# A change to a kernel

A Trainium2 kernel in raw Bass. Each change is traced through the code before it is run; then its result is given, and at the end why.

## The inputs

From the reference program:

~~~python
kernel_name = 'mk_perceiver_d1_seqx_r2_d7e19f'
~~~

The reference program's inputs, by name, type and shape:

~~~text
x: float32 [64, 32, 2048]
ctx_4096: float32 [64, 257, 2048]
L0_attn_Wq: float32 [2048, 64, 32]
L0_attn_bq: float32 [64, 32]
L0_attn_Wk: float32 [2048, 64, 1]
L0_attn_bk: float32 [64, 1]
L0_attn_Wv: float32 [2048, 64, 1]
L0_attn_bv: float32 [64, 1]
L0_ffn_weight_q3: int32 [131072, 32]
L0_ffn_weight_ranges: float16 [131072, 2]
L0_ffn_bias: float16 [2048]
~~~

## The kernel

This version passes the check below. Parts that the changes do not touch are left out, as marked.

~~~python
from contextlib import ExitStack
import concourse.bass as bass
from concourse import mybir
F32 = mybir.dt.float32
F16 = mybir.dt.float16
BF16 = mybir.dt.bfloat16
I32 = mybir.dt.int32
NS = 4
LEVELS = 7.0
ALU = mybir.AluOpType
ACT = mybir.ActivationFunctionType
AX = mybir.AxisListType
P = 128
EPS = 1e-5
LO = 2048.0
class Shared:
    def __init__(self, xa, x2, last, row_slots, xb, w_low_last, prod, w_high_last, keysT, w_high_2, xn1T, step_of, least_of, rng,
                 qkv, top, den, num, rden, o, q_rows, ranges, rng_loaded, rows_loaded, range_step, ranges_ready,
                 scaled, w_ready):
        self.xa, self.x2 = xa, x2
        self.last, self.row_slots = last, row_slots
        self.xb, self.w_low_last = xb, w_low_last
        self.prod, self.w_high_last = prod, w_high_last
        self.keysT, self.w_high_2 = keysT, w_high_2
        self.xn1T, self.step_of, self.least_of, self.rng = xn1T, step_of, least_of, rng
        self.qkv, self.top, self.den, self.num, self.rden, self.o = qkv, top, den, num, rden, o
        self.q_rows, self.ranges = q_rows, ranges
        self.rng_loaded, self.rows_loaded = rng_loaded, rows_loaded
        self.range_step, self.ranges_ready = range_step, ranges_ready
        self.scaled, self.w_ready = scaled, w_ready
def wait(eng, sem, value):
    if isinstance(value, int) and value <= 0:
        return
    eng.wait_ge(sem, value)
def pass_by(eng, passed):
    eng.sem_inc(passed, 1)
def at(eng, value):
    return value if isinstance(value, int) else eng.snap(value)
def late(i, turns):
    return not isinstance(i, int) or i >= turns
def chain(eng, sem, base):
    state = [0]
    def link(instruction):
        state[0] += 1
        instruction.then_inc(sem, 1)
        eng.wait_ge(sem, base + state[0])
    return link
def build(nc, x, ctx_kv, Wq, bq, Wk, bk, Wv, bv, q3, ranges, bias, out):
    B, Q, D = x.shape
    K = ctx_kv.shape[1]
    DH, H = Wq.shape[1], Wq.shape[2]
    NB = P // Q
    NT = B // NB
    DC = D // P
    KC = K // P
    DB = D // 512
    CPB = 512 // P
    NW = 3 * DH
    GROUP = q3.shape[1]
    G = D // GROUP
    assert K == KC * P + 1 and D == DH * H and NT % 2 == 0
    x_tok = x.rearrange("b q d -> (b q) d")
    out_tok = out.rearrange("b q d -> (b q) d")
    x2_dram = nc.dram_tensor("x2_scratch", (B * Q, D), F32).ap()
    with ExitStack() as ctx:
        def sb(name, shape, dt):
            return ctx.enter_context(nc.sbuf_tensor(name, shape, dt))
        def sem(name):
            return ctx.enter_context(nc.semaphore(name))
        ident = sb("ident", [P, P], F32)
        consts = sb("consts", [P, len(NORM_CONSTS)], F32)
        consts_ready = sem("consts_ready")
        OT = D // P
        xa = sb("xa", [P, 2, D], F32)
        last = sb("last", [P, 2, D], F32)
        xb = sb("xb", [P, 2, D], F32)
        prod = sb("prod", [P, 2 * D], F32)
        xn1T = sb("xn1T", [P, DC, P], F32)
        keysT = sb("keysT", [P, 2 * D], F32)
        steps = xn1T[:].rearrange("p c n -> p (c n)")
        shared = Shared(
            xa=xa, x2=xa,
            last=last, row_slots=[last[:, n, :] for n in range(2)] + [keysT[:, n * D:(n + 1) * D] for n in range(2)],
            xb=xb, w_low_last=xb[:].rearrange("p a d -> p (a d)").bitcast(F16)
                               .rearrange("p (c n) -> p c n", n=512),
            prod=prod[:].rearrange("p (s q k) -> p s q k", s=NS, k=DH),
            w_high_last=prod[:].bitcast(F16).rearrange("p (c n) -> p c n", n=512),
            keysT=keysT[:], w_high_2=keysT[:].bitcast(F16).rearrange("p (c n) -> p c n", n=512),
            xn1T=xn1T,
            step_of=steps[:, 0:OT * G].rearrange("p (t g) -> p t g", g=G),
            least_of=steps[:, OT * G:2 * OT * G].rearrange("p (t g) -> p t g", g=G),
            rng=xa[:, 0, :].bitcast(F16)[:, 0:OT * G * 2].rearrange("p (t g r) -> p t g r", g=G, r=2),
            qkv=sb("qkv", [P, 2, 3 * DH], F32),
            top=sb("top", [P, 2, DH], F32),
            den=sb("den", [P, DH], F32),
            num=sb("num", [P, DH], F32),
            rden=sb("rden", [P, DH], F32),
            o=sb("o", [P, DH], F32),
            q_rows=q3.rearrange("(t p g) r -> t p (g r)", p=P, g=G),
            ranges=ranges.rearrange("(t p g) r -> p t g r", p=P, g=G),
            rng_loaded=sem("rng_loaded"),
            rows_loaded=[sem(f"rows_loaded{n}") for n in range(4)],
            range_step=sem("range_step"),
            ranges_ready=sem("ranges_ready"),
            scaled=sem("scaled"),
            w_ready=sem("w_ready"))
        attention(nc, ident, consts, consts_ready, x_tok, ctx_kv, Wq, bq, Wk, bk, Wv, bv, x2_dram, shared,
                  NT, NB, Q, D, DC, KC, DB, CPB, DH, H, NW, GROUP, G)
        feed_forward(nc, ident, consts, x2_dram, bias, out_tok, shared, NT, D, DC, DB, CPB, DH, H, GROUP, G)
EARLY_ROWS = 8
def row_slot(t):
    return t % 4 if t < EARLY_ROWS else t % 2
def rows_landed(t):
    return 16 * (t // 4 + 1 if t < EARLY_ROWS else (t - EARLY_ROWS) // 2 + EARLY_ROWS // 4 + 1)
def scale_rows(nc, dve, w, t, GROUP, G):
    rows = w.row_slots[row_slot(t)]
    dve.wait_ge(w.rows_loaded[row_slot(t)], rows_landed(t))
    nc.vector.tensor_tensor(rows.rearrange("p (g r) -> p g r", r=GROUP),
                            rows.bitcast(I32).rearrange("p (g r) -> p g r", r=GROUP),
                            w.step_of[:, t, :].unsqueeze(2).broadcast_to((P, G, GROUP)),
                            ALU.mult).then_inc(w.scaled, 1)
def add_least(nc, pool, w, t, GROUP, G):
    pool.wait_ge(w.scaled, t + 1)
    rows = w.row_slots[row_slot(t)].rearrange("p (g r) -> p g r", r=GROUP)
    nc.gpsimd.tensor_tensor(rows, rows, w.least_of[:, t, :].unsqueeze(2).broadcast_to((P, G, GROUP)),
                            ALU.add).then_inc(w.w_ready, 1)
def norm_factors(nc, pool, link, stats, factors, consts):
    v, y, a, r, nb = (factors[:, n:n + 1] for n in range(5))
    minus_half, eps, three_halves, minus_one = (consts[:, n:n + 1] for n in range(4))
    link(nc.gpsimd.tensor_tensor(v, stats[:, 1:2], eps, ALU.add))
    link(nc.gpsimd.tensor_tensor(y, v, minus_half, ALU.pow))
    link(nc.gpsimd.tensor_tensor(a, y, y, ALU.mult))
    link(nc.gpsimd.tensor_tensor(a, a, v, ALU.mult))
    link(nc.gpsimd.tensor_tensor(a, a, minus_half, ALU.mult))
    link(nc.gpsimd.tensor_tensor(a, a, three_halves, ALU.add))
    link(nc.gpsimd.tensor_tensor(r, y, a, ALU.mult))
    link(nc.gpsimd.tensor_tensor(a, stats[:, 0:1], r, ALU.mult))
    return nc.gpsimd.tensor_tensor(nb, a, minus_one, ALU.mult)
NORM_LINKS = 8
NORM_CONSTS = (-0.5, EPS, 1.5, -1.0)
CONSTS_READY = 6
def attention(nc, ident, consts, consts_ready, x_tok, ctx_kv, Wq, bq, Wk, bk, Wv, bv, x2_dram, shared,
              NT, NB, Q, D, DC, KC, DB, CPB, DH, H, NW, GROUP, G):
    SCALE = float(DH) ** -0.5
    DS = DH // NS
    K0 = KC * P
    WRING = 4
    XN2_PAIR = 4
    PROJECT_AT = 8
    PV_ORDER = tuple(range(1, DB)) + (0,)
    EXP_AFTER = (1, 3, 5, 7)
    W_EARLY, W_HALF, W_MORE = 2, 4, 8
    with ExitStack() as ctx:
        def sb(name, shape, dt=F32):
            return ctx.enter_context(nc.sbuf_tensor(name, shape, dt))
        def psum(name, shape):
            return ctx.enter_context(nc.psum_tensor(name, shape, F32))
        def sem(name):
            return ctx.enter_context(nc.semaphore(name))
        xa, xb, xn1T, last, prod = shared.xa, shared.xb, shared.xn1T, shared.last, shared.prod
        qkv, top, den, num, rden, o = shared.qkv, shared.top, shared.den, shared.num, shared.rden, shared.o
        keys = sb("keys", [P, DB + 1, NB, KC, 512])
        xn = sb("xn", [P, D])
        xn2T = sb("xn2T", [P, DC, P])
        keysT = shared.keysT.rearrange("p (r b k) -> p r b k", b=NB, k=K0)
        wqkv = sb("wqkv", [P, DC, NW])
        bias_qkv = sb("bias_qkv", [P, NW])
        wstage = ([prod[:, 2 * h:2 * h + 2].rearrange("p s q k -> p (s q k)") for h in range(2)]
                  + [keys[:, 0, 2 * h:2 * h + 2].rearrange("p b c n -> p (b c n)") for h in range(2)])
        junk = sb("junk", [P, D], BF16)
        probs = sb("probs", [P, K0])
        probsT = sb("probsT", [P, KC, P])
        bn1 = sb("bn1", [P, DB, 6])
        bn2 = sb("bn2", [P, DB, 6])
        mv1 = sb("mv1", [P, 2])
        mv2 = sb("mv2", [P, 2])
        nf1 = sb("nf1", [P, 5])
        nf2 = sb("nf2", [P, 5])
        s_last = sb("s_last", [P, 2])
        row = sb("row", [P, 8])
        kext = sb("kext", [P, 2])
        qlow = sb("qlow", [P, DH])
        bank = [psum(f"bank{n}", [P, 512]) for n in range(4)]
        scores = psum("scores", [P, 512])
        pvb = [psum(f"pv{n}", [P, 512]) for n in range(2)]
        qkv_sums = psum("qkv_sums", [P, 512])
        x_loaded = [sem(f"x_loaded{n}") for n in range(2)]
        last_loaded = [sem(f"last_loaded{n}") for n in range(2)]
        keys_loaded = [sem(f"keys_loaded{n}") for n in range(DB + 1)]
        w_loaded = [sem(f"w_loaded{n}") for n in range(WRING)]
        small_loaded = sem("small_loaded")
        wkv_loaded = sem("wkv_loaded")
        w_summed = sem("w_summed")
        bank_full = [sem(f"bank_full{n}") for n in range(4)]
        bank_emptied = [sem(f"bank_emptied{n}") for n in range(4)]
        chunk_scored = sem("chunk_scored")
        qkv_done = sem("qkv_done")
        qkv_read = sem("qkv_read")
        probsT_done = sem("probsT_done")
        probsT_read = sem("probsT_read")
        pv_filled = sem("pv_filled")
        pv_emptied = sem("pv_emptied")
        stats1_ready = sem("stats1_ready")
        stats2_ready = sem("stats2_ready")
        factors1_ready = sem("factors1_ready")
        factors2_ready = sem("factors2_ready")
        xn1_ready = sem("xn1_ready")
        xn2_ready = sem("xn2_ready")
        last_scored = sem("last_scored")
        negmax_ready = sem("negmax_ready")
        probs_ready = sem("probs_ready")
        residual_ready = sem("residual_ready")
        top_ready = sem("top_ready")
        prod_ready = sem("prod_ready")
        exp_ready = sem("exp_ready")
        den_ready = sem("den_ready")
        weighted_ready = sem("weighted_ready")
        num_ready = sem("num_ready")
        o_ready = sem("o_ready")
        x2_ready = sem("x2_ready")
        x2_stored = [sem(f"x2_stored{n}") for n in range(2)]
        softmax_step = sem("softmax_step")
        dve_passed = sem("dve_passed")
        sp_passed = sem("sp_passed")
        top_step = sem("top_step")
        ext_step = sem("ext_step")
        bn1_step = sem("bn1_step")
        bn2_step = sem("bn2_step")
        rden_step = sem("rden_step")
        bias_step = sem("bias_step")
        outer_step = sem("outer_step")
        norm1_step = sem("norm1_step")
        norm2_step = sem("norm2_step")
        def xn1_use(i):
            return 1 if isinstance(i, int) and i == 0 else i * 10
        def pair_use(i, j):
            if isinstance(i, int) and i == 0:
                return j + 2
            return i * 10 + (j + 1 if j < XN2_PAIR else j + 2)
        def xn2_use(i):
            return i * 10 + (XN2_PAIR + 1) if not isinstance(i, int) or i < NT else i * 10
        def tiles(eng, tile):
            tile(0, 0)
            tile(1, 1)
            with eng.Fori(1, NT // 2 - 1) as j:
                tile(j * 2, 0)
                tile(j * 2 + 1, 1)
            tile(NT - 2, 0)
            tile(NT - 1, 1)
        def landed(i, p):
            return i * 8 + (16 - 8 * p)
        def slot(d, p):
            return DB if d == 0 and p == 1 else d
        def keys_landed(i, p, d):
            return landed(i, p) * NB if d == 0 else (i + 1) * (16 * NB)
        block = ctx.enter_context(nc.Block())
        @block.sync
        def _(sp):
            def load_x(i, p, freed=0):
                row0 = at(sp, i * P)
                wait(sp, residual_ready, freed)
                sp.dma_start(xa[:, p, :], x_tok[bass.ds(row0, P), :]).then_inc(x_loaded[p], 16)
            def load_last(i, p):
                batch = [at(sp, i * NB + b) for b in range(NB)]
                wait(sp, residual_ready, i - 1)
                for b in range(NB):
                    sp.dma_start(last[b * Q:(b + 1) * Q, p, :],
                                 ctx_kv[bass.ds(batch[b], 1), K0, :].broadcast_to((Q, D))
                                 ).then_inc(last_loaded[p], 16)
            def load_block(i, p, d, batch):
                for b in range(NB):
                    sp.dma_start(keys[:, slot(d, p), b],
                                 ctx_kv[bass.ds(batch[b], 1), 0:K0, d * 512:(d + 1) * 512]
                                 .rearrange("a (c p) n -> p (a c) n", p=P)
                                 ).then_inc(keys_loaded[slot(d, p)], 16)
            def load_first(i, p):
                batch = [at(sp, i * NB + b) for b in range(NB)]
                wait(sp, pv_filled, i * DB - DB)
                pass_by(sp, sp_passed)
                load_block(i, p, 0, batch)
            def load_others(i, p):
                batch = [at(sp, i * NB + b) for b in range(NB)]
                for n, d in enumerate(PV_ORDER[:-1]):
                    wait(sp, pv_filled, i * DB + (n + 1 - DB))
                    pass_by(sp, sp_passed)
                    load_block(i, p, d, batch)
            def store_x2(m, p):
                row0 = at(sp, m * P)
                wait(sp, x2_ready, m + 1)
                sp.dma_start(x2_dram[bass.ds(row0, P), :], xb[:, p, :]).then_inc(x2_stored[p], 16)
            load_x(0, 0)
            load_first(0, 0)
            load_others(0, 0)
            load_last(0, 0)
            load_x(1, 1)
            load_last(1, 1)
            load_first(1, 1)
            def tile(i, p):
                if late(i, 2):
                    store_x2(i - 2, p)
                if not isinstance(i, int) or i + 1 < NT:
                    load_others(i + 1, 1 - p)
                if not isinstance(i, int) or i + 2 < NT:
                    load_x(i + 2, p, freed=i + 1)
                    load_last(i + 2, p)
                    if isinstance(i, int) and i == 0:
                        sp.wait_ge(w_summed, DC)
                    load_first(i + 2, p)
            tiles(sp, tile)
            sp.wait_ge(residual_ready, NT - 1)
            sp.dma_start(shared.rng, shared.ranges).then_inc(shared.rng_loaded, 16)
            sp.dma_start(last[:, 0, :].bitcast(I32), shared.q_rows[0]).then_inc(shared.rows_loaded[0], 16)
            sp.wait_ge(residual_ready, NT)
            sp.dma_start(last[:, 1, :].bitcast(I32), shared.q_rows[1]).then_inc(shared.rows_loaded[1], 16)
            sp.wait_ge(chunk_scored, NT * DC)
            for t in (2, 3):
                sp.dma_start(shared.row_slots[t].bitcast(I32), shared.q_rows[t]).then_inc(shared.rows_loaded[t], 16)
            for p in range(2):
                sp.wait_ge(x2_stored[p], 16 * (NT // 2 - 1))
        @block.tensor
        def _(pe):
            def turn(n, s, blocks):
                wait(pe, bank_emptied[s], n - 1)
                for j, block_in in enumerate(blocks):
                    mm = nc.tensor.transpose(bank[s][:, j * P:(j + 1) * P], block_in, ident[:])
                mm.then_inc(bank_full[s], 1)
            def turn_tokens(n, source):
                for u in range(4):
                    turn(n, u, [source[:, (4 * u + j) * P:(4 * u + j + 1) * P] for j in range(4)])
            def turn_chunk(i, p, c):
                block_slot = slot(c // CPB, p)
                if c % CPB == 0:
                    pe.wait_ge(keys_loaded[block_slot], keys_landed(i, p, c // CPB))
                for h in range(2):
                    turn(pair_use(i, c // 2), 2 * (c % 2) + h,
                         [keys[:, block_slot, 2 * h + b, kc, (c % CPB) * P:(c % CPB + 1) * P]
                          for b in range(2) for kc in range(KC)])
            def score_chunk(i, c):
                if c == 0:
                    wait(pe, probsT_read, i)
                if c % 4 == 0:
                    pe.wait_ge(bank_emptied[c // 4], xn1_use(i))
                for h in range(2):
                    pe.wait_ge(bank_emptied[2 * (c % 2) + h], pair_use(i, c // 2))
                for b in range(NB):
                    mm = nc.tensor.matmul(scores[b * Q:(b + 1) * Q, 0:K0], xn1T[:, c, b * Q:(b + 1) * Q],
                                          keysT[:, c % 4, b, :], start=(c == 0), stop=(c == DC - 1))
                mm.then_inc(chunk_scored, 1)
            def project(i):
                wait(pe, qkv_read, i - 1)
                for u in range(4):
                    pe.wait_ge(bank_emptied[u], xn2_use(i))
                for c in range(DC):
                    mm = nc.tensor.matmul(qkv_sums[:, 0:NW], xn2T[:, c, :], wqkv[:, c, :],
                                          start=(c == 0), stop=(c == DC - 1))
                mm.then_inc(qkv_done, 1)
            def turn_xn1(i):
                pe.wait_ge(xn1_ready, i + 1)
                turn_tokens(xn1_use(i), xn)
            def turn_ahead(i, p):
                turn_xn1(i)
                turn_chunk(i, p, 0)
                turn_chunk(i, p, 1)
# ... lines 364 to 406 left out
        def _(act):
            def empty(n, s, target):
                act.wait_ge(bank_full[s], n)
                nc.scalar.copy(target, bank[s][:]).then_inc(bank_emptied[s], 1)
            def empty_tokens(n, target):
                for u in range(4):
                    empty(n, u, target[:, 4 * u:4 * u + 4, :].rearrange("p c n -> p (c n)"))
            def exp_slice(m, s):
                act.wait_ge(prod_ready, m * NS + (s + 1))
                nc.scalar.activation(prod[:, s], prod[:, s], ACT.Exp, scale=SCALE).then_inc(exp_ready, 1)
            def empty_chunk(i, c):
                wait(act, chunk_scored, i * DC + (c - 3))
                for h in range(2):
                    empty(pair_use(i, c // 2), 2 * (c % 2) + h,
                          keysT[:, c % 4, 2 * h:2 * h + 2, :].rearrange("p b k -> p (b k)"))
            def tile(i, p):
                for c in range(DC):
                    if c >= 2:
                        empty_chunk(i, c)
                    if c == 2 * XN2_PAIR - 1 and late(i, 1):
                        empty_tokens(xn2_use(i), xn2T)
                    if c in EXP_AFTER and late(i, 2):
                        exp_slice(i - 2, EXP_AFTER.index(c))
                act.wait_ge(negmax_ready, i + 1)
                wait(act, probsT_done, i)
# ... lines 432 to 449 left out
        def _(dve):
            def stats1(i, p):
                dve.wait_ge(x_loaded[p], landed(i, p))
                wait(dve, factors1_ready, i)
                for d in range(DB):
                    nc.vector.bn_stats(bn1[:, d], xa[:, p, d * 512:(d + 1) * 512]).then_inc(bn1_step, 1)
                dve.wait_ge(bn1_step, (i + 1) * DB)
                pass_by(dve, dve_passed)
                nc.vector.bn_aggr(mv1[:], bn1[:].rearrange("p d s -> p (d s)")).then_inc(stats1_ready, 1)
            def normalise(i, factors_ready, xn_ready, target, source, factors):
                dve.wait_ge(factors_ready, i + 1)
                nc.vector.tensor_scalar(target, source, factors[:, 3:4], factors[:, 4:5], ALU.mult,
                                        ALU.add).then_inc(xn_ready, 1)
            def qkv_out(i, p):
                q, k = qkv[:, p, 0:DH], qkv[:, p, DH:2 * DH]
                dve.wait_ge(qkv_done, i)
                nc.vector.tensor_tensor(qkv[:, p], qkv_sums[:, 0:NW], bias_qkv[:], ALU.add).then_inc(qkv_read, 1)
                dve.wait_ge(qkv_read, i)
                nc.vector.tensor_reduce(kext[:, 0:1], k, AX.X, ALU.max).then_inc(ext_step, 1)
                nc.vector.tensor_reduce(kext[:, 1:2], k, AX.X, ALU.min).then_inc(ext_step, 1)
                dve.wait_ge(ext_step, i * 2)
                nc.vector.tensor_scalar(qlow[:], q, kext[:, 1:2], None, ALU.mult).then_inc(top_step, 1)
                dve.wait_ge(top_step, i)
                nc.vector.scalar_tensor_tensor(top[:, p], q, kext[:, 0:1], qlow[:],
                                               ALU.mult, ALU.max).then_inc(top_ready, 1)
            def sum_probs(m, s):
                dve.wait_ge(exp_ready, m * NS + (s + 1))
                nc.vector.tensor_reduce(den[:, s * DS:(s + 1) * DS], prod[:, s], AX.X,
                                        ALU.add).then_inc(den_ready, 1)
            def sum_weighted(m, s):
                dve.wait_ge(weighted_ready, m * NS + (s + 1))
                nc.vector.tensor_reduce(num[:, s * DS:(s + 1) * DS], prod[:, s], AX.X,
                                        ALU.add).then_inc(num_ready, 1)
            def finish_self(m):
                dve.wait_ge(den_ready, m * NS + NS)
                nc.vector.reciprocal(rden[:], den[:]).then_inc(rden_step, 1)
                dve.wait_ge(rden_step, m + 1)
                dve.wait_ge(num_ready, m * NS + NS)
                nc.vector.tensor_tensor(o[:], num[:], rden[:], ALU.mult).then_inc(o_ready, 1)
            def sum_heads(c):
                dve.wait_ge(w_loaded[c % WRING], 16 * (c // WRING + 1))
                nc.vector.tensor_reduce(wqkv[:, c, 0:DH],
                                        wstage[c % WRING].rearrange("p (d h) -> p d h", h=H),
                                        AX.X, ALU.add).then_inc(w_summed, 1)
            def score_last(i, p):
                dve.wait_ge(last_loaded[p], i * (8 * NB) + (16 - 8 * p) * NB)
                dve.wait_ge(xn1_ready, i + 1)
                nc.vector.tensor_tensor_reduce(out=junk[:], in0=xn[:], in1=last[:, p, :], scale=1.0,
                                               scalar=0.0, op0=ALU.mult, op1=ALU.add,
                                               accum_out=s_last[:, p:p + 1]).then_inc(last_scored, 1)
            def tile(i, p):
                link = chain(dve, softmax_step, i * 4)
                more = not isinstance(i, int) or i + 1 < NT
                if isinstance(i, int) and i == 1:
                    for c in range(W_EARLY):
                        sum_heads(c)
                if late(i, 2):
# ... lines 507 to 525 left out
                if isinstance(i, int) and i == 1:
                    for c in range(W_EARLY, W_HALF):
                        sum_heads(c)
                dve.wait_ge(chunk_scored, (i + 1) * DC)
# ... lines 530 to 542 left out
                if isinstance(i, int) and i == 1:
                    for c in range(W_HALF, W_MORE):
                        sum_heads(c)
                dve.wait_ge(residual_ready, i + 1)
# ... lines 547 to 557 left out
                if isinstance(i, int) and i == 1:
                    for c in range(W_MORE, DC):
                        sum_heads(c)
                if isinstance(i, int) and i == NT - 1:
# ... lines 562 to 592 left out
        def _(pool):
            def factors(i, step, mv, nf, stats_ready, factors_ready, xn_ready):
                link = chain(pool, step, i * NORM_LINKS)
                pool.wait_ge(stats_ready, i + 1)
                wait(pool, xn_ready, i)
                norm_factors(nc, pool, link, mv, nf, consts).then_inc(factors_ready, 1)
            def product(m, p, s):
                n = m * NS + (s + 1)
                S = prod[:, s]
                nc.gpsimd.tensor_tensor(S, qkv[:, p, s * DS:(s + 1) * DS].unsqueeze(2).broadcast_to((P, DS, DH)),
                                        qkv[:, p, DH:2 * DH].unsqueeze(1).broadcast_to((P, DS, DH)),
                                        ALU.mult).then_inc(outer_step, 1)
                pool.wait_ge(outer_step, n)
                nc.gpsimd.tensor_tensor(S, S, top[:, p, s * DS:(s + 1) * DS].unsqueeze(2)
                                        .broadcast_to((P, DS, DH)), ALU.subtract).then_inc(prod_ready, 1)
            def weigh(m, p, s):
                pool.wait_ge(den_ready, m * NS + (s + 1))
                S = prod[:, s]
                nc.gpsimd.tensor_tensor(S, S, qkv[:, p, 2 * DH:3 * DH].unsqueeze(1).broadcast_to((P, DS, DH)),
                                        ALU.mult).then_inc(weighted_ready, 1)
            def products(m, p, slices):
                pool.wait_ge(top_ready, m + 1)
                for s in slices:
                    product(m, p, s)
            def add_self(m, p):
                pool.wait_ge(o_ready, m + 1)
                rows = xb[:, p, :].rearrange("p (d h) -> p d h", h=H)
                nc.gpsimd.tensor_tensor(rows, rows,
                                        o[:].unsqueeze(2).broadcast_to((P, DH, H)),
                                        ALU.add).then_inc(x2_ready, 1)
            def tile(i, p):
                for s in range(NS):
                    weigh(i - 2, p, s)
                add_self(i - 2, p)
                if not isinstance(i, int) or i + 1 < NT:
                    factors(i + 1, norm1_step, mv1, nf1, stats1_ready, factors1_ready, xn1_ready)
                products(i - 1, 1 - p, range(NS))
                factors(i, norm2_step, mv2, nf2, stats2_ready, factors2_ready, xn2_ready)
# ... lines 631 to 642 left out
            def load_w(c):
                wait(pool, w_summed, c - WRING + 1)
                if c == 2:
                    pool.wait_ge(pv_filled, DB)
                pool.dma_start(wstage[c % WRING], Wq[c * P:(c + 1) * P].rearrange("p d h -> p (d h)")
                               ).then_inc(w_loaded[c % WRING], 16)
# ... lines 649 to 656 left out
            factors(0, norm2_step, mv2, nf2, stats2_ready, factors2_ready, xn2_ready)
            for c in range(2, W_HALF):
                load_w(c)
            factors(2, norm1_step, mv1, nf1, stats1_ready, factors1_ready, xn1_ready)
            for c in range(W_HALF, DC):
                load_w(c)
            factors(1, norm2_step, mv2, nf2, stats2_ready, factors2_ready, xn2_ready)
# ... lines 664 to 672 left out
def feed_forward(nc, ident, consts, x2_dram, bias, out_tok, shared, NT, D, DC, DB, CPB, DH, H, GROUP, G):
    SCALE = float(DH) ** -0.5
    DS = DH // NS
    SELF_ADDS = (5, 11)
    SELF_PRODUCTS = (5, 6, 7, 8)
    SELF_EXPS = (5, 6, 7, 8)
    SELF_SUMS = {5: (0,), 6: (1,), 7: (2,), 8: (3,), 10: (4, 5), 11: (6, 7)}
    SELF_WEIGHS = {9: (0, 1), 10: (2, 3)}
    SELF_FINISH = 11
    SELF_STORES = (7, 12)
    OT = D // P
    with ExitStack() as ctx:
        def sb(name, shape, dt=F32):
            return ctx.enter_context(nc.sbuf_tensor(name, shape, dt))
        def sem(name):
            return ctx.enter_context(nc.semaphore(name))
# ... lines 689 to 693 left out
        def x2(i, p):
            return shared.x2[:, p, :] if isinstance(i, int) and i < 2 else shared.last[:, p, :]
# ... lines 696 to 703 left out
        bank = [ctx.enter_context(nc.psum_tensor(f"turned{n}", [P, 512], F32)) for n in range(4)]
        y = [ctx.enter_context(nc.psum_tensor(f"y{n}", [P, 512], F32)) for n in range(DB)]
# ... lines 706 to 734 left out
        TPB = CPB
        def tiles(eng, tile):
            with eng.Fori(1, NT // 2 - 1) as j:
                tile(j * 2, 0)
                tile(j * 2 + 1, 1)
            tile(NT - 2, 0)
            tile(NT - 1, 1)
        def more(i):
            return not isinstance(i, int) or i + 1 < NT
        def landed(i, p):
            return i * 8 + (16 - 8 * p)
        def rows_use(t):
            return t + 1 if t < TPB else t + 3
        def rows_beside(d, p):
            t = TPB * (d + 1) + 2 * p
            if d == DB - 1:
                return (), ()
            if d == 0:
                return ((t - 1,), (t, t + 1)) if p == 1 else ((), (t,))
            return (t,), (t + 1,)
        def token_use(i):
            return TPB + 1 + i if isinstance(i, int) and i < 2 else i + (OT + 1)
# ... lines 757 to 759 left out
            def load_x2(i, p, freed=None):
                row0 = at(sp, i * P)
                if freed is not None:
                    sp.wait_ge(*freed)
                sp.dma_start(x2(i, p), x2_dram[bass.ds(row0, P), :]).then_inc(x2_loaded[p], 16)
            def store(i, p, count):
                row0 = at(sp, i * P)
                sp.wait_ge(y_emptied, count)
                sp.dma_start(out_tok[bass.ds(row0, P), :], x2(i, p)).then_inc(out_stored[p], 16)
            def load_rows(t):
                sp.wait_ge(turned_full[3], rows_use(t - (4 if t < EARLY_ROWS + 2 else 2)))
                sp.dma_start(row_slots[row_slot(t)].bitcast(I32), shared.q_rows[t]
                             ).then_inc(shared.rows_loaded[row_slot(t)], 16)
            def store_self(m, p):
                sp.wait_ge(self_added, p + 1)
                sp.dma_start(x2_dram[m * P:(m + 1) * P, :], xb[:, p, :]).then_inc(self_stored, 16)
# ... lines 776 to 787 left out
            def tile(i, p):
                if more(i):
                    load_x2(i + 1, 1 - p, freed=(out_stored[1 - p], landed(i - 1, 1 - p)))
                store(i, p, (i + 1) * DB)
# ... lines 792 to 796 left out
            def turn(n, s, blocks):
                wait(pe, turned_emptied[s], n - 1)
                for j, block_in in enumerate(blocks):
                    mm = nc.tensor.transpose(bank[s][:, j * P:(j + 1) * P], block_in, ident[:])
                mm.then_inc(turned_full[s], 1)
            def turn_tokens(i):
                pe.wait_ge(xn3_ready, i + 1)
                for u in range(4):
                    turn(token_use(i), u, [xn3[:, (4 * u + j) * P:(4 * u + j + 1) * P] for j in range(4)])
            def turn_rows(t):
                pe.wait_ge(shared.w_ready, t + 1)
                for u in range(4):
                    turn(rows_use(t), u, [row_slots[row_slot(t)][:, (4 * u + j) * P:(4 * u + j + 1) * P] for j in range(4)])
# ... lines 810 to 835 left out
            def tile(i, p):
                pe.wait_ge(small_ready, i + 1)
                for d in range(DB):
                    if d == 2 and more(i):
                        turn_tokens(i + 1)
                    product(p, d, d, i * DB + d)
# ... lines 842 to 844 left out
            def token_high(i, p):
                for u in range(4):
                    act.wait_ge(turned_full[u], token_use(i))
                    nc.scalar.copy(x_high[:, p, 4 * u:4 * u + 4, :].rearrange("p c n -> p (c n)"),
                                   bank[u][:]).then_inc(high_ready, 1)
            def rows_high(t):
                if t == OT - TPB:
                    act.wait_ge(self_totals, NS)
                for u in range(4):
                    act.wait_ge(turned_full[u], rows_use(t))
                    nc.scalar.activation(w_high[t // TPB][:, 4 * u:4 * u + 4, (t % TPB) * P:(t % TPB + 1) * P],
                                         bank[u][:].rearrange("p (c n) -> p c n", n=P), ACT.Copy,
                                         scale=1.0 / LO).then_inc(high_ready, 1)
# ... lines 858 to 868 left out
            def tile(i, p):
                if more(i):
                    token_high(i + 1, 1 - p)
# ... lines 872 to 874 left out
            def stats(i, p):
                dve.wait_ge(x2_loaded[p], landed(i, p))
                wait(dve, factors3_ready, i)
                for d in range(DB):
                    nc.vector.bn_stats(bn3[:, d], x2(i, p)[:, d * 512:(d + 1) * 512]).then_inc(bn3_step, 1)
                dve.wait_ge(bn3_step, (i + 1) * DB)
                pass_by(dve, dve_passed3)
                nc.vector.bn_aggr(mv3[:], bn3[:].rearrange("p d s -> p (d s)")).then_inc(stats3_ready, 1)
            def normalise(i, p):
                dve.wait_ge(factors3_ready, i + 1)
                if late(i, 1):
                    dve.wait_ge(turned_full[3], token_use(i - 1) if isinstance(i, int) else i + OT)
                nc.vector.tensor_scalar(xn3[:], x2(i, p), nf3[:, 3:4], nf3[:, 4:5], ALU.mult,
                                        ALU.add).then_inc(xn3_ready, 1)
            def token_low(i, p):
                for u in range(4):
                    dve.wait_ge(high_ready, 4 * (token_use(i) - 1) + u + 1 if isinstance(i, int)
                                else i * 4 + (4 * OT + u + 1))
                    part = slice(4 * u, 4 * u + 4)
                    nc.vector.tensor_tensor(x_low[:, p, part, :].rearrange("p c n -> p (c n)"), bank[u][:],
                                            x_high[:, p, part, :].rearrange("p c n -> p (c n)"),
                                            ALU.subtract).then_inc(turned_emptied[u], 1)
                nc.vector.tensor_scalar(x_small[:, p], x_high[:, p], 1.0 / LO, None,
                                        ALU.mult).then_inc(small_ready, 1)
            def rows_low(t):
                if t == OT - TPB:
                    dve.wait_ge(self_stored, 32)
                for u in range(4):
                    part = (slice(None), slice(4 * u, 4 * u + 4), slice((t % TPB) * P, (t % TPB + 1) * P))
                    dve.wait_ge(high_ready, 4 * (rows_use(t) - 1) + u + 1)
                    nc.vector.scalar_tensor_tensor(w_low[t // TPB][part], w_high[t // TPB][part], -LO,
                                                   bank[u][:].rearrange("p (c n) -> p c n", n=P),
                                                   ALU.mult, ALU.add).then_inc(turned_emptied[u], 1)
            def add_residual(i, p, d, bank_of, filled):
                dve.wait_ge(y_filled, filled)
                part = x2(i, p)[:, d * 512:(d + 1) * 512]
                nc.vector.tensor_tensor(part, y[bank_of][:], part, ALU.add).then_inc(y_emptied, 1)
            def sum_self(s):
                if s < NS:
                    dve.wait_ge(before_rden, 1)
                    dve.wait_ge(self_exps, s + 1)
                    nc.vector.tensor_reduce(den[:, s * DS:(s + 1) * DS], prod[:, s], AX.X,
                                            ALU.add).then_inc(self_summed, 1)
                else:
                    s -= NS
                    dve.wait_ge(before_ready, 1)
                    dve.wait_ge(self_weighted, s + 1)
                    nc.vector.tensor_reduce(num[:, s * DS:(s + 1) * DS], prod[:, s], AX.X,
                                            ALU.add).then_inc(self_totals, 1)
            def sum_weighted_before(s):
                nc.vector.tensor_reduce(num[:, s * DS:(s + 1) * DS], prod[:, s], AX.X,
                                        ALU.add).then_inc(before_totals, 1)
            def finish_before():
                nc.vector.reciprocal(rden[:], den[:]).then_inc(before_rden, 1)
                dve.wait_ge(before_rden, 1)
                dve.wait_ge(before_totals, NS)
                nc.vector.tensor_tensor(o[:], num[:], rden[:], ALU.mult).then_inc(before_ready, 1)
            def finish_self():
                dve.wait_ge(before_ready, 1)
                dve.wait_ge(self_summed, NS)
                nc.vector.reciprocal(rden[:], den[:]).then_inc(self_rden, 1)
                dve.wait_ge(self_rden, 1)
                dve.wait_ge(self_totals, NS)
                dve.wait_ge(self_added, 1)
                nc.vector.tensor_tensor(o[:], num[:], rden[:], ALU.mult).then_inc(self_ready, 1)
# ... lines 940 to 974 left out
            def tile(i, p):
                if more(i):
                    stats(i + 1, 1 - p)
                    normalise(i + 1, 1 - p)
                dve.wait_ge(biased, i + 1)
                for d in range(DB):
                    if d == 2 and more(i):
                        token_low(i + 1, 1 - p)
                    add_residual(i, p, d, d, i * DB + (d + 1))
            tiles(dve, tile)
        @block.gpsimd
        def _(pool):
            def factors(i):
                link = chain(pool, norm3_step, i * NORM_LINKS)
                pool.wait_ge(stats3_ready, i + 1)
                wait(pool, xn3_ready, i)
                norm_factors(nc, pool, link, mv3, nf3, consts).then_inc(factors3_ready, 1)
            def add_bias(i, p):
                pool.wait_ge(xn3_ready, i + 1)
                nc.gpsimd.tensor_tensor(x2(i, p), x2(i, p), bias_row[:], ALU.add).then_inc(biased, 1)
            def add_self(p):
                rows = xb[:, p, :].rearrange("p (d h) -> p d h", h=H)
                nc.gpsimd.tensor_tensor(rows, rows, o[:].unsqueeze(2).broadcast_to((P, DH, H)),
                                        ALU.add).then_inc(self_added, 1)
            def product(s):
                S = prod[:, s]
                nc.gpsimd.tensor_tensor(S, qkv[:, 1, s * DS:(s + 1) * DS].unsqueeze(2).broadcast_to((P, DS, DH)),
                                        qkv[:, 1, DH:2 * DH].unsqueeze(1).broadcast_to((P, DS, DH)),
                                        ALU.mult).then_inc(self_step, 1)
                pool.wait_ge(self_step, s + 1)
                nc.gpsimd.tensor_tensor(S, S, top[:, 1, s * DS:(s + 1) * DS].unsqueeze(2)
                                        .broadcast_to((P, DS, DH)), ALU.subtract).then_inc(self_products, 1)
            def weigh(s):
                pool.wait_ge(self_summed, s + 1)
                S = prod[:, s]
                nc.gpsimd.tensor_tensor(S, S, qkv[:, 1, 2 * DH:3 * DH].unsqueeze(1).broadcast_to((P, DS, DH)),
                                        ALU.mult).then_inc(self_weighted, 1)
# ... lines 1012 to 1035 left out
            def tile(i, p):
                if more(i):
                    factors(i + 1)
                    add_bias(i + 1, 1 - p)
            tiles(pool, tile)
_INS = ["x", "ctx_4096", "L0_attn_Wq", "L0_attn_bq", "L0_attn_Wk", "L0_attn_bk", "L0_attn_Wv", "L0_attn_bv",
        "L0_ffn_weight_q3", "L0_ffn_weight_ranges", "L0_ffn_bias"]
def kernel(**inputs):
# ... lines 1044 to 1048 left out
    for name in _INS:
        a = np.ascontiguousarray(inputs[name])
        arrays[name] = a
        args.append(nc.dram_tensor(name, a.shape, mybir.dt.from_np(a.dtype), kind="ExternalInput").ap())
    shape = arrays["x"].shape
    out = nc.dram_tensor("out", shape, F32, kind="ExternalOutput").ap()
# ... lines 1055 to 1057 left out
~~~

## The check

Each version is built for the chip and then run in the instruction-level simulator with its race detector on. The run must end, and the outputs must be finite and agree with the reference within bounds. A version can fail by a data race, a semaphore race, a deadlock, NaN or inf, wrong values, a read of memory that it has not written, or a refusal by the build. The simulator fills memory that was never written with NaN and refuses most reads of bytes that still belong to an earlier tile.

## Change 1, to the kernel above

~~~diff
--- before.py
+++ after.py
@@ -149,7 +149,7 @@
     PROJECT_AT = 8
     PV_ORDER = tuple(range(1, DB)) + (0,)
     EXP_AFTER = (1, 3, 5, 7)
-    W_EARLY, W_HALF, W_MORE = 2, 4, 8
+    W_EARLY, W_HALF, W_MORE = 2, 7, 9
     with ExitStack() as ctx:
         def sb(name, shape, dt=F32):
             return ctx.enter_context(nc.sbuf_tensor(name, shape, dt))
~~~

### Trace

1. One hunk. `W_EARLY, W_HALF, W_MORE` goes from 2, 4, 8 to 2, 7, 9. Printed users are the three DVE `sum_heads` ranges at `i == 1` (plus the unchanged early range) and the two Pool `load_w` ranges around `factors(2, norm1_step, ...)`. Touched: `wstage` ring (4 slots), `wqkv`, `w_loaded`, `w_summed`. No shape or new operand.

2. Sizes. `turn_tokens` covers 16 blocks of 128, so D = 2048, DC = 16, DB = 4. DVE in tile 1 sums 0-1, then 2-6 (was 2-3), then 7-8 (was 4-7), then 9-15 (was 8-15). Every c from 0 to 15 is summed once. Pool's printed loops still take 2-15 once each: 2-6, then 7-15. Loads 0 and 1 are presumably in left-out lines 649 to 656, which the change does not edit.

3. Do the ring counts survive? `sum_heads(c)` waits `w_loaded[c % WRING]` for `16 * (c // WRING + 1)`: c = 2 waits 16 on slot 2, c = 6 waits 32 on slot 2, c = 15 waits 64 on slot 3. `load_w(c)` waits `w_summed >= c - 3`, so load 6 starts only after three sums have completed, including sum 2, the last reader of slot 2. Each slot has one DMA in flight, and the full count is awaited, as the Trainium skill's DMA page requires. No overwrite or ambiguous count results.

4. Could the stage bytes collide with something else? Slots 0-1 lie in `prod`, slots 2-3 in `keys[:, 0]`. Load 2 waits `pv_filled >= 4`, when tile 0's PV products are complete. SP's `load_first(2, 0)` waits `w_summed >= 16`, so keys return only after the last stage read. Moving sums earlier leaves both guards in place.

5. Now Pool's order. Before: `factors(0, norm2)`, loads 2-3, `factors(2, norm1)`. Load 3 has `wait(pool, w_summed, 0)`, which returns at once; only load 2's PV wait mattered. Thus the loads ahead of the factors for tile 2 required no head sum. After: loads 2, 3, 4, 5, 6 come first. Load 4 needs `w_summed >= 1`, load 5 needs 2, load 6 needs 3. The early DVE range supplies just 2. The third increment is `sum_heads(2)`, the first instruction of DVE's middle range.

6. The new edge is therefore: `factors1_ready = 3` waits for Pool to pass load 6, which waits for DVE to pass everything ahead of its middle range. Does DVE need `factors1_ready = 3` before then? `normalise(2, factors1_ready, ...)` would wait `factors_ready >= 3`. Its call lies in left-out lines of DVE `tile` (507 to 525, 530 to 542 or 547 to 557), so the position is not printed.

7. What do the printed lines say about that position? `xn1_use(i + 1)` is 20 for tile 2, directly after tile 1's last pair use 19; `turn_xn1` turns `xn` after tile 1's chunks. ACT's tile starts at c = 2, so chunks 0 and 1 and the next tokens are handled ahead. Pool's ordinary `tile` places `factors(i + 1, norm1_step, ...)` before `products(i - 1, ...)` and before the norm2 factors, so early in the tile. Such an arrangement fits DVE doing stats and normalising tile i + 1 while PE scores tile i, before `dve.wait_ge(chunk_scored, (i + 1) * DC)`. The middle sums sit immediately ahead of that wait.

8. If so, the circle is: DVE waits factors1 = 3; Pool waits `w_summed` = 3 at load 6; `sum_heads(2)` is behind DVE's wait in the same in-order queue. No other engine increments `w_summed`. It would stop on every schedule. If the call comes after the middle sums, load 6 proceeds after sum 2, sum 6 follows it, and no circle forms.

9. Remaining places: loads 7 and 8 need sums through 4 and 5, already in the middle range; loads 9-15 need up to 12 sums, which the last range feeds in turn. `factors(1, norm2)` still follows load 15, so that end gains no new dependency.

10. Weighing. Races and values close through step 3's counts and step 4's waits. The one risk is load 6, the first whose sum is not in the early range, now ahead of tile 2's factors. The deciding call is unprinted; the pipeline's layout favours an early normalise. The forecast is a hang in tile 1, with real doubt.

Verdict before the run: it deadlocks (chance of passing: 36 in 100).

### Result

The version deadlocked.

~~~text
DeadlockException: Deadlock detected!
simulate(): machine quiescent with 6 timeline(s) still parked — deadlock:
  Core 0: DVE waits for PL, PL waits for DVE.
  The program has branches, so an instruction said to be still to come may never run.
  Core 0: DVE is stuck at I-3684 (TensorScalarPtr, kernel.py:461): factors1_ready (Sem143) is 2 and must be >= 3. PL I-4325 (TensorTensor, kernel.py:138) would add 1, but comes 10 instructions after I-4306, where PL is stuck; 3 more instructions would add to it.
  Core 0: PL is stuck at I-4306 (DMACopy, kernel.py:647): w_summed (Sem125) is 2 and must be >= 3. DVE I-3689 (TensorReduce, kernel.py:491) would add 1, but comes 4 instructions after I-3684, where DVE is stuck; 13 more instructions would add to it.
  Core 0: ACT is stuck at I-2991 (EventSemaphore, just before kernel.py:432): negmax_ready (Sem148) is 1 and must be >= 2. DVE I-3703 (TensorScalarPtr, kernel.py:533) would add 1, but comes 12 instructions after I-3684, where DVE is stuck; 4 more instructions would add to it.
  Core 0: SP is stuck at I-114 (EventSemaphore, just before kernel.py:272): w_summed (Sem125) is 2 and must be >= 16. DVE I-3689 (TensorReduce, kernel.py:491) would add 1, but comes 4 instructions after I-3684, where DVE is stuck; 13 more instructions would add to it.
  Core 0: PE is stuck at I-1129 (EventSemaphore, just before kernel.py:325): xn1_ready (Sem145) is 2 and must be >= 3. DVE I-3684 (TensorScalarPtr, kernel.py:461) would add 1, but DVE is stuck at it; 3 more instructions would add to it.
~~~

## Trying a fix

Step 8's circle: DVE I-3684 in `normalise` needs `factors1_ready` 3, while Pool I-4306, load 6, needs `w_summed` 3. The raised `W_HALF` set it off. The `load_w` split must follow early sums plus ring slots, keeping the new DVE ranges and assuming nothing of left-out lines.

~~~diff
--- before.py
+++ after.py
@@ -656,8 +656,8 @@
                 load_w(c)
             factors(0, norm2_step, mv2, nf2, stats2_ready, factors2_ready, xn2_ready)
-            for c in range(2, W_HALF):
+            for c in range(2, W_EARLY + WRING):
                 load_w(c)
             factors(2, norm1_step, mv1, nf1, stats1_ready, factors1_ready, xn1_ready)
-            for c in range(W_HALF, DC):
+            for c in range(W_EARLY + WRING, DC):
                 load_w(c)
             factors(1, norm2_step, mv2, nf2, stats2_ready, factors2_ready, xn2_ready)
~~~

Loads 2 to 5 need at most two sums, which the early range supplies, so Pool reaches tile 2's factors and DVE can pass `normalise`. Load 6 then needs only sum 2, and every later load needs a sum three places back. Each load still occurs once with the same guards. The remaining risk is a left-out dependency around the longer middle sums or the last head loads; it looks small. Chance of passing: 93 in 100.

The patched version passed the check.

The run confirms that the circle is gone; it was not run on a chip. The patch cures it and gives up only load 6 ahead of the factors, keeping the new DVE ranges. "must follow early sums plus ring slots" is too strict: that sum, 6, is the highest safe end, and 4 passed before. "every later load needs a sum three places back" is false: `load_w(c)` needs sums through c - 4, four back.

## Why change 1 failed

The waits decide it: `load_w(c)` needs c - 3 sums, and Pool can issue ahead of tile 2's factors only loads whose sums DVE finishes before its `normalise`, the `W_EARLY` ones. Before the change, loads 2 and 3 needed no sum.

A chip would very likely hang too (not run): each engine runs its own instruction stream, and the Trainium skill's page on debugging hangs names an unsatisfiable set of semaphore waits as a usual cause.

The trace in hindsight. The forecast was right. Step 5 found the new need, and step 8 drew the exact cycle.

Step 9 is false: "loads 9-15 need up to 12 sums, which the last range feeds in turn". Load 9 needs 6 sums and load 10 needs 7, given by ranges 0-1 and 2-6; loads 11 and 12 need 8 and 9, completed by sums 7 and 8. The last range, 9-15, completes the count only for loads 13 to 15 (10, 11 and 12 sums). The same step's "sums through 4 and 5" holds only as counts: by index, loads 7 and 8 need sums through 3 and 4, which are still in the middle range.

Steps 7 and 8 rested on the left-out `normalise` call. The message settles that doubt by placing the call ahead of the middle sums. The patched version leaves those sums where the change put them and passes.

To carry over. When loads of a ring are moved ahead of other work on the issuing queue, compare the consumer count the last moved load needs with the sums the consumer can finish without that work. Here the limit is `W_EARLY + WRING` = 6 for the exclusive end of the first printed `load_w` loop.
